# Graph convolution, temporal convolution and recurrent message passing over 16 token sequences

A Trainium2 kernel in raw Bass, and a series of changes to it. Each change is traced through the code, then its result is given.

The kernel runs three blocks over 16 samples of 1024 tokens and 256 channels, with explicit semaphores between the engines' instruction streams. `block_gcn` sends six stages of matmul jobs through eight PSUM banks, counted by `job_ready` and `job_taken`, and stores its result `res` from two slots. `block_conv` loops over samples: the vector engine normalises and splits the input and builds transformed planes, the tensor engine runs four product streams into `cps`, and `take_a`, `take_uv` and `finish` combine them in `y0` and `y1`. `Chain` orders dependent instructions on one engine by counting their completions, with a base of turn number times steps per turn. `block_message` then runs 32 half-sample turns of kernel, gate and normalisation work, with its first and last four turns outside the loop.

## The inputs

The reference program's inputs, by name, type and shape:

~~~text
x: float32 [16, 1024, 256]
adj: float32 [16, 1024, 1024]
L0_gnn_W1: float32 [5, 256, 512]
L0_gnn_b1: float32 [5, 512]
L0_gnn_W2: float32 [5, 512, 256]
L0_gnn_b2: float32 [5, 256]
L0_gnn_fusion_w: float32 [5]
L1_gnn_w_se: float32 [3, 256]
L1_gnn_b_se: float32 [3]
L1_gnn_conv1_w: float32 [256, 256, 1]
L1_gnn_bn1_g: float32 [256]
L1_gnn_bn1_b: float32 [256]
L1_gnn_bn1_m: float32 [256]
L1_gnn_bn1_v: float32 [256]
L1_gnn_conv2_w: float32 [256, 256, 17]
L1_gnn_bn2_g: float32 [256]
L1_gnn_bn2_b: float32 [256]
L1_gnn_bn2_m: float32 [256]
L1_gnn_bn2_v: float32 [256]
L1_gnn_w_msg: float32 [256, 256]
L1_gnn_b_msg: float32 [256]
L1_gnn_w_ih: float32 [768, 512]
L1_gnn_b_ih: float32 [768]
L1_gnn_w_hh: float32 [768, 256]
L1_gnn_b_hh: float32 [768]
~~~

## The kernel

This version passes the check below. Parts that the changes do not touch are left out, as marked.

~~~python
from contextlib import ExitStack
import concourse.bass as bass
import numpy as np
from concourse import mybir
F32 = mybir.dt.float32
F32R = mybir.dt.float32r
ALU = mybir.AluOpType
ACT = mybir.ActivationFunctionType
AX_X = mybir.AxisListType.X
P = 128
B, N, D = 16, 1024, 256
KB = D // P
NT = N // P
HALF = N // 2
EPS = 1e-5
ROWS0 = 13
GROUPS = [list(range(25)), list(range(9)), [0, 9, 10, 11, 12, 13, 14], [6, 7, 8, 12, 13, 14], [3, 4, 5, 9, 10, 11]]
NG = len(GROUPS)
DH = 512
EB = DH // P
PER_TILE = [4, 8, 16, 16, 16]
TILES = [(g, i) for g in range(NG) for i in range(B // PER_TILE[g])]
NTILE = len(TILES)
QB = 4
NQ = B // QB
QROWS = QB * 2 * ROWS0
TAPS, PAD = 17, 8
NJ = 6
MARGIN = 4
HW_ = MARGIN + HALF + 6
TW = MARGIN + HALF + 4
NW = NJ * 4 - 1
STREAMS = ("sum", "diff", "first", "last")
TAP_OF = {"first": 0, "sum": 1, "diff": 2, "last": 3}
def plane_of(stream, j):
    p = 3 * j - PAD + (0 if stream == "first" else 1)
    return p % 2, (p - p % 2) // 2 + MARGIN
class Chain:
    def __init__(self, eng, sem, per):
        self.eng, self.sem, self.per = eng, sem, per
    def begin(self, turn):
        self.base, self.k = turn * self.per, 0
    def step(self, ins):
        ins.then_inc(self.sem, 1)
        self.k += 1
    def wait(self):
        wait(self.eng, self.sem, self.base + self.k)
    def end(self):
        assert self.k == self.per, (self.k, self.per)
def wait(eng, sem, value):
    if isinstance(value, int) and value <= 0:
        return
    eng.wait_ge(sem, value)
def f32(ap):
    return ap.bitcast(F32)
def three(nc, out, wh, wl, xh, xl, start, stop):
    nc.tensor.matmul(out, wh, xh, start=start, stop=False)
    nc.tensor.matmul(out, wh, xl, start=False, stop=False)
    return nc.tensor.matmul(out, wl, xh, start=False, stop=stop)
def block_gcn(nc, io, wch, wcl, w1h, w1l, delta):
    with ExitStack() as ctx:
        sb = lambda n, s, dt=F32: ctx.enter_context(nc.sbuf_tensor(n, s, dt))
        sem = lambda n: ctx.enter_context(nc.semaphore(n))
# ... lines 64 to 69 left out
        w2r = sb("gcn_w2", [P, 2, EB, D])
        sel = sb("gcn_sel", [P, NQ, NG, QROWS])
        ident = sb("gcn_ident", [P, P])
        b1 = sb("gcn_b1", [P, NG, EB])
# ... lines 74 to 80 left out
        fs = sb("gcn_fs", [P, 4])
        res = sb("gcn_res", [P, 2, D])
        raw = sb("conv_raw", [P, NJ * 3, D])
        pm = sb("conv_pm", [P, NJ, D])
        raw1 = sb("conv1_raw", [P, KB, D])
        agg_flat = aggT[:, :, :, :].rearrange("p t k n -> p t (k n)")
        banks = [ctx.enter_context(nc.psum_tensor(f"gcn_ps{i}", [P, 512], F32)) for i in range(8)]
        c_loaded, x_loaded, sel_loaded = sem("c_loaded"), sem("x_loaded"), sem("sel_loaded")
        w1_loaded, w2_loaded = [sem(f"w1_loaded{i}") for i in (0, 1)], [sem(f"w2_loaded{i}") for i in (0, 1)]
        raw_loaded, raw1_loaded, raw_used = sem("raw_loaded"), sem("raw1_loaded"), sem("raw_used")
        deg_ready, pow_ready, adj_ready = sem("deg_ready"), sem("pow_ready"), sem("adj_ready")
        fmax_ready, fexp_ready, fw_ready = sem("fmax_ready"), sem("fexp_ready"), sem("fw_ready")
        job_ready, job_taken = sem("job_ready"), sem("job_taken")
        pool_chain, dve_chain = sem("pool_chain"), sem("gcn_dve_chain")
        stored = [sem(f"gcn_stored{i}") for i in (0, 1)]
        T0, T1, T2, T3, T4, T5 = (NTILE * i for i in range(6))
        last_of = {g: max(t for t, (gg, _) in enumerate(TILES) if gg == g) for g in range(NG)}
        block = ctx.enter_context(nc.Block())
        @block.sync
        def _(sp):
            for dst, src in ((ident[:, :], io["ident"]), (adj[:, :, :], io["gcn_adj"]), (fw[:, :], io["fusion_w"]),
                             (b1[:, :, :], io["gcn_b1"]), (b2[:, :, :], io["gcn_b2"])):
                sp.dma_start(dst, src).then_inc(c_loaded, 16)
            sp.dma_start(xg[:, :, :], io["gcn_x"]).then_inc(x_loaded, 16)
            for g in range(2):
                sp.dma_start(w1r[:, g, :, :], io["gcn_w1"][:, g]).then_inc(w1_loaded[g], 16)
            sp.dma_start(raw[:, :, :], io["conv2_w"][:, 0]).then_inc(raw_loaded, 16)
            for g in range(2):
                sp.dma_start(w2r[:, g, :, :], io["gcn_w2"][:, g]).then_inc(w2_loaded[g], 16)
            sp.dma_start(raw1[:, :, :], io["conv1_w"]).then_inc(raw1_loaded, 16)
            sp.dma_start(sel[:, :, :, :], io["gcn_sel"]).then_inc(sel_loaded, 16)
            for g in range(2, NG):
                wait(sp, job_ready, T2 + last_of[g - 2] + 1)
                sp.dma_start(w1r[:, g % 2, :, :], io["gcn_w1"][:, g]).then_inc(w1_loaded[g % 2], 16)
            wait(sp, raw_used, 1)
            sp.dma_start(raw[:, :, :], io["conv2_w"][:, 1]).then_inc(raw_loaded, 16)
            for g in range(2, NG):
                wait(sp, job_ready, T3 + last_of[g - 2] + 1)
                sp.dma_start(w2r[:, g % 2, :, :], io["gcn_w2"][:, g]).then_inc(w2_loaded[g % 2], 16)
            for q in range(NQ):
                wait(sp, job_taken, T5 + q + 1)
                sp.dma_start(delta[q], res[0:QROWS, q % 2, :]).then_inc(stored[q % 2], 16)
            for n in (0, 1):
                sp.wait_ge(stored[n], 16 * NQ // 2)
        @block.gpsimd
        def _(pool):
            nc.gpsimd.memset(mhalf[:, :], -0.5).then_inc(pool_chain, 1)
            nc.gpsimd.memset(ones[:, :], 1.0).then_inc(pool_chain, 1)
            pool.wait_ge(pool_chain, 2)
            pool.wait_ge(deg_ready, 1)
            nc.gpsimd.tensor_tensor(dinv[:, :], deg[:, :], mhalf[:, :], ALU.pow).then_inc(pow_ready, 1)
        @block.vector
        def _(dve):
            ch = Chain(dve, dve_chain, 0)
            ch.begin(0)
            dve.wait_ge(c_loaded, 80)
            for t in range(NTILE):
# ... lines 138 to 161 left out
            for kb in range(KB):
# ... lines 163 to 185 left out
                for r, src in ((1, g0), (2, g2)):
                    last = nc.vector.tensor_tensor(wcl[:, kb, r:NW:4, :], src,
                                                   f32(wch[:, kb, r:NW:4, :]), ALU.subtract)
                    if r == 1:
                        ch.step(last)
                last.then_inc(raw_used, 1)
            dve.wait_ge(raw1_loaded, 16)
            ch.step(nc.vector.tensor_copy(w1h[:, :, :], raw1[:, :, :]))
# ... lines 194 to 196 left out
        def _(pe):
            def job(n):
                if n >= 8:
                    pe.wait_ge(job_taken, n - 7)
                return banks[n % 8]
            pe.wait_ge(c_loaded, 80)
            for t in range(NTILE):
                ps = job(T0 + t)
                pe.wait_ge(adj_ready, t + 1)
                nc.tensor.transpose(ps[:, 0:P], adj[:, t, :], ident[:, :]).then_inc(job_ready, 1)
            pe.wait_ge(x_loaded, 16)
            for t in range(NTILE):
                ps = job(T1 + t)
                pe.wait_ge(job_taken, T0 + t + 1)
                for kb in range(KB):
                    last = nc.tensor.matmul(ps[:, kb * P:(kb + 1) * P], xg[:, t, kb * P:(kb + 1) * P], adjT[:, t, :],
                                            start=True, stop=True)
                last.then_inc(job_ready, 1)
            for t, (g, _) in enumerate(TILES):
                ps = job(T2 + t)
                pe.wait_ge(job_taken, T1 + t + 1)
                pe.wait_ge(w1_loaded[g % 2], 16 * (g // 2 + 1))
                for eb in range(EB):
                    for kb in range(KB):
                        last = nc.tensor.matmul(ps[:, eb * P:(eb + 1) * P], w1r[:, g % 2, kb, eb * P:(eb + 1) * P],
                                                aggT[:, t, kb, :], start=(kb == 0), stop=(kb == KB - 1))
                last.then_inc(job_ready, 1)
            for t, (g, _) in enumerate(TILES):
                ps = job(T3 + t)
                pe.wait_ge(job_taken, T2 + t + 1)
                pe.wait_ge(w2_loaded[g % 2], 16 * (g // 2 + 1))
                for eb in range(EB):
                    last = nc.tensor.matmul(ps[:, 0:D], hidT[:, t, eb, :], w2r[:, g % 2, eb, :],
                                            start=(eb == 0), stop=(eb == EB - 1))
                last.then_inc(job_ready, 1)
            pe.wait_ge(pool_chain, 2)
            for t, (g, _) in enumerate(TILES):
                ps = job(T4 + t)
                pe.wait_ge(job_taken, T3 + t + 1)
                nc.tensor.matmul(ps[:, 0:D], adjT[:, t, :], xg[:, t, :], start=True, stop=False)
                nc.tensor.matmul(ps[:, 0:D], ones[0:1, :], b2[0:1, g, :], start=False,
                                 stop=True).then_inc(job_ready, 1)
            pe.wait_ge(sel_loaded, 16)
            pe.wait_ge(job_taken, T5)
            for q in range(NQ):
                ps = job(T5 + q)
                for g in range(NG):
                    t = TILES.index((g, q * QB // PER_TILE[g]))
                    last = nc.tensor.matmul(ps[0:QROWS, 0:D], sel[:, q, g, :], agg_flat[:, t, :],
                                            start=(g == 0), stop=(g == NG - 1))
                last.then_inc(job_ready, 1)
        @block.scalar
        def _(act):
            act.wait_ge(c_loaded, 80)
            act.wait_ge(fmax_ready, 1)
            nc.scalar.activation(fw[:, :], fw[:, :], ACT.Exp).then_inc(fexp_ready, 1)
            def ready(n):
                act.wait_ge(job_ready, n + 1)
                return banks[n % 8]
            for t in range(NTILE):
                nc.scalar.activation(adjT[:, t, :], ready(T0 + t)[:, 0:P], ACT.Copy,
                                     scale=dinv[:, t:t + 1]).then_inc(job_taken, 1)
            for t in range(NTILE):
                nc.scalar.activation(agg_flat[:, t, :], ready(T1 + t)[:, 0:D], ACT.Copy).then_inc(job_taken, 1)
            for t, (g, _) in enumerate(TILES):
                ps = ready(T2 + t)
                for eb in range(EB):
                    last = nc.scalar.activation(hidT[:, t, eb, :], ps[:, eb * P:(eb + 1) * P], ACT.Relu,
                                                bias=b1[:, g, eb:eb + 1])
                last.then_inc(job_taken, 1)
            for t in range(NTILE):
                nc.scalar.activation(xg[:, t, :], ready(T3 + t)[:, 0:D], ACT.Copy).then_inc(job_taken, 1)
            act.wait_ge(fw_ready, 1)
            for t, (g, _) in enumerate(TILES):
                nc.scalar.activation(agg_flat[:, t, :], ready(T4 + t)[:, 0:D], ACT.Relu,
                                     scale=fw[:, g:g + 1]).then_inc(job_taken, 1)
            for q in range(NQ):
                ps = ready(T5 + q)
                if q >= 2:
                    act.wait_ge(stored[q % 2], 16 * (q // 2))
                nc.scalar.activation(res[0:QROWS, q % 2, :], ps[0:QROWS, 0:D], ACT.Copy).then_inc(job_taken, 1)
def block_conv(nc, io, wch, wcl, w1h, w1l, delta, xT, xcT):
    with ExitStack() as ctx:
        sb = lambda n, s, dt=F32: ctx.enter_context(nc.sbuf_tensor(n, s, dt))
        sem = lambda n: ctx.enter_context(nc.semaphore(n))
        xin = sb("xin", [P, NT, D])
        dl = sb("dl", [ROWS0, 2, D])
        stats = sb("stats", [P, NT, 6])
        mv = sb("mv", [P, NT, 2])
# ... lines 286 to 302 left out
        prep = [ctx.enter_context(nc.psum_tensor(f"prep{i}", [P, 512], F32)) for i in range(4)]
        cps = [ctx.enter_context(nc.psum_tensor(f"cps{i}", [P, 512], F32)) for i in range(4)]
# ... lines 305 to 311 left out
        a_taken, uv_taken, y0_taken, y1_taken = sem("a_taken"), sem("uv_taken"), sem("y0_taken"), sem("y1_taken")
        uv_chain, z_ready, xc_ready = sem("uv_chain"), sem("z_ready"), sem("xc_ready")
        x_stored, xres_loaded, xc_stored = sem("x_stored"), sem("xres_loaded"), sem("xc_stored")
        bn_chain, bn_ready, bn_pow = sem("bn_chain"), sem("bn_ready"), sem("bn_pow")
        block = ctx.enter_context(nc.Block())
        @block.sync
        def _(sp):
            sp.dma_start(ident[:, :], io["ident"]).then_inc(c_loaded, 16)
            sp.dma_start(bn[:, :, :, :], io["bn"]).then_inc(c_loaded, 16)
            def load_x(b):
                wait(sp, t_ready, b * 4)
                sp.dma_start(xin[:, :, :], io["x"][b]).then_inc(x_loaded, 16)
                wait(sp, xn_ready, b)
                sp.dma_start(dl[:, :, :], delta[b]).then_inc(d_loaded, 16)
            def store_xT(b):
                wait(sp, x32_ready, (b + 1) * 4)
                sp.dma_start(xT[b], x32[:, :, :]).then_inc(x_stored, 16)
            def load_xres(b):
                wait(sp, xc_stored, b * 16)
                wait(sp, x_stored, (b + 1) * 16)
                sp.dma_start(xres[:, :, :], xT[b]).then_inc(xres_loaded, 16)
            def store_xc(b):
                wait(sp, xc_ready, (b + 1) * 4)
                sp.dma_start(xcT[b], xres[:, :, :]).then_inc(xc_stored, 16)
            load_x(0)
            store_xT(0)
            load_x(1)
            def turn(b):
                load_xres(b)
                store_xT(b + 1)
                load_x(b + 2)
                store_xc(b)
            turn(0)
            with nc.sync.Fori(4, B + 1) as i:
                turn(i - 3)
            load_xres(B - 2)
            store_xT(B - 1)
            store_xc(B - 2)
            load_xres(B - 1)
            store_xc(B - 1)
            wait(sp, x_stored, B * 16)
            wait(sp, xc_stored, B * 16)
        @block.gpsimd
        def _(pool):
            nc.gpsimd.memset(mhalf[:, :], -0.5).then_inc(pool_chain, 1)
            nc.gpsimd.memset(eps[:, :], EPS).then_inc(pool_chain, 1)
            pool.wait_ge(pool_chain, 2)
            pool.wait_ge(bn_ready, 1)
            for i in range(2):
                nc.gpsimd.tensor_scalar(bn[:, i, 3, :], bn[:, i, 3, :], EPS, None, ALU.add).then_inc(pool_chain, 1)
                pool.wait_ge(pool_chain, 3 + i)
                nc.gpsimd.tensor_tensor(bn[:, i, 3, :], bn[:, i, 3, :], mhalf[:, 0:KB], ALU.pow).then_inc(bn_pow, 1)
            with nc.gpsimd.Fori(0, B) as b:
                pool.wait_ge(stats_ready, b + 1)
                nc.gpsimd.tensor_tensor(rstd[:, :], mv[:, :, 1], eps[:, :], ALU.add).then_inc(pool_chain, 1)
                pool.wait_ge(pool_chain, b + 5)
                nc.gpsimd.tensor_tensor(rstd[:, :], rstd[:, :], mhalf[:, :], ALU.pow).then_inc(rstd_ready, 1)
        @block.scalar
        def _(act):
            def copy_x32(b):
                wait(act, x_stored, b * 16)
                wait(act, xsplit, b * 2)
                for i in range(4):
                    act.wait_ge(t_ready, b * 4 + i + 1)
                    q, kb = divmod(i, KB)
                    nc.scalar.activation(x32[:, kb, q * HALF:(q + 1) * HALF], prep[i][:, :],
                                         ACT.Copy).then_inc(x32_ready, 1)
            def conv1_out(b):
                wait(act, planes["jump"], b)
                for i in range(4):
                    act.wait_ge(c1_ready, b * 4 + i + 1)
                    q, kb = divmod(i, KB)
                    nc.scalar.activation(h[:, kb, q, MARGIN:MARGIN + HALF], prep[i][:, :], ACT.Relu,
                                         bias=bns[:, 0, 1, kb:kb + 1],
                                         scale=bns[:, 0, 0, kb:kb + 1]).then_inc(h_ready, 1)
            def take_a(b):
                for kb in range(KB):
                    act.wait_ge(m_ready["sum"], b * 2 + kb + 1)
                    wait(act, z_ready, b * 4)
                    nc.scalar.activation(y1[:, kb, :], cps[kb][:, :], ACT.Copy).then_inc(a_taken, 1)
            def relu_out(b):
                for i in range(4):
                    q, kb = divmod(i, KB)
                    act.wait_ge(z_ready, b * 4 + i + 1)
                    part = xres[:, kb, q * HALF:(q + 1) * HALF]
                    nc.scalar.activation(part, part, ACT.Relu, bias=bns[:, 1, 1, kb:kb + 1]).then_inc(xc_ready, 1)
            act.wait_ge(bn_ready, 2)
            copy_x32(0)
            conv1_out(0)
            def turn(b):
                take_a(b)
                copy_x32(b + 1)
                conv1_out(b + 1)
                relu_out(b)
            turn(0)
            with nc.scalar.Fori(1, B - 1) as b:
                turn(b)
            take_a(B - 1)
            relu_out(B - 1)
        @block.vector
        def _(dve):
            ln = Chain(dve, ln_chain, 2)
            xs = Chain(dve, xs_chain, 2)
            pl = Chain(dve, planes_chain, 6 + 6 + 4)
            uv = Chain(dve, uv_chain, 2)
            bc = Chain(dve, bn_chain, 0)
            bc.begin(0)
            bc.step(nc.vector.memset(h[:, :, :, 0:MARGIN], 0.0))
            bc.step(nc.vector.memset(h[:, :, :, MARGIN + HALF:HW_], 0.0))
# ... lines 421 to 423 left out
            dve.wait_ge(bn_pow, 2)
            bc.step(nc.vector.tensor_tensor(bns[:, :, 0, :], bn[:, :, 0, :], bn[:, :, 3, :], ALU.mult))
            bc.wait()
            bc.step(nc.vector.tensor_tensor(bn[:, :, 2, :], bn[:, :, 2, :], bns[:, :, 0, :], ALU.mult))
            bc.wait()
            nc.vector.tensor_tensor(bns[:, :, 1, :], bn[:, :, 1, :], bn[:, :, 2, :], ALU.subtract).then_inc(bn_ready, 1)
            dve.wait_ge(bn_ready, 2)
            def layer_norm(b):
                ln.begin(b)
                wait(dve, stats_ready, b)
                dve.wait_ge(x_loaded, (b + 1) * 16)
                dve.wait_ge(d_loaded, (b + 1) * 16)
                rows = xin[0:ROWS0, 0:NT:NT // 2, :]
                ln.step(nc.vector.tensor_tensor(rows, rows, dl[:, :, :], ALU.add))
                ln.wait()
                for t in range(NT):
                    last = nc.vector.bn_stats(stats[:, t, :], xin[:, t, :])
                ln.step(last)
                ln.wait()
                wait(dve, rstd_ready, b)
                wait(dve, xn_ready, b)
                nc.vector.memset(held[:, :], 0.0)
                for t in range(NT):
                    last = nc.vector.bn_aggr(mv[:, t, :], stats[:, t, :])
                last.then_inc(stats_ready, 1)
                dve.wait_ge(rstd_ready, b + 1)
                for t in range(NT):
                    last = nc.vector.tensor_scalar(xin[:, t, :], xin[:, t, :], mv[:, t, 0:1], rstd[:, t:t + 1],
                                                   ALU.subtract, ALU.mult)
                last.then_inc(xn_ready, 1)
                ln.end()
            def split_x(b):
                xs.begin(b)
                for q in range(2):
                    dve.wait_ge(x32_ready, b * 4 + 2 * q + 2)
                    wait(dve, c1_ready, b * 4 + 2 * q)
                    part = x32[:, :, q * HALF:(q + 1) * HALF]
                    xs.step(nc.vector.tensor_copy(xh[:, :, :], part))
                    xs.wait()
                    nc.vector.tensor_tensor(xl[:, :, :], part, f32(xh[:, :, :]), ALU.subtract).then_inc(xsplit, 1)
                xs.end()
            def transform(b, kind):
                for kb in range(KB):
# ... lines 467 to 470 left out
                    elif kind == "sum":
                        pl.step(nc.vector.tensor_tensor(t[:, 0, :], e[:, 0:TW], o[:, 0:TW], ALU.add))
                        pl.step(nc.vector.tensor_tensor(t[:, 1, :], o[:, 0:TW], e[:, 1:TW + 1], ALU.add))
                    else:
                        pl.step(nc.vector.tensor_tensor(t[:, 0, :], o[:, 0:TW], e[:, 0:TW], ALU.subtract))
                        pl.step(nc.vector.tensor_tensor(t[:, 1, :], e[:, 1:TW + 1], o[:, 0:TW], ALU.subtract))
# ... lines 477 to 481 left out
            def transforms_first(b):
                pl.begin(b)
                dve.wait_ge(h_ready, (b + 1) * 4)
                wait(dve, planes["jump"], b)
                wait(dve, m_ready["sum"], b * 2)
                transform(b, "sum")
                wait(dve, m_ready["diff"], b * 2)
                dve.wait_ge(planes["sum"], b + 1)
                transform(b, "diff")
            def transform_last(b):
                wait(dve, m_ready["last"], b * 2)
                dve.wait_ge(planes["diff"], b + 1)
                transform(b, "jump")
                pl.end()
            def take_uv(b):
                uv.begin(b)
                wait(dve, z_ready, b * 4)
                for kb in range(KB):
                    dve.wait_ge(m_ready["diff"], b * 2 + kb + 1)
                    dve.wait_ge(a_taken, b * 2 + kb + 1)
                    uv.step(nc.vector.tensor_tensor(y0[:, kb, :], y1[:, kb, :], cps[2 + kb][:, :], ALU.add))
                    uv.wait()
                    nc.vector.tensor_tensor(y1[:, kb, :], y1[:, kb, :], cps[2 + kb][:, :],
                                            ALU.subtract).then_inc(uv_taken, 1)
            def finish(b, y, stream, op, taken, q):
                if q == 0:
                    dve.wait_ge(xres_loaded, (b + 1) * 16)
                uv.wait()
                dve.wait_ge(uv_taken, (b + 1) * 2)
                for kb in range(KB):
                    dve.wait_ge(m_ready[stream], b * 2 + kb + 1)
                    nc.vector.tensor_tensor(y[:, kb, :], y[:, kb, :], cps[2 * q + kb][:, :], op).then_inc(taken, 1)
                    dve.wait_ge(taken, b * 2 + kb + 1)
                    part = xres[:, kb, q * HALF:(q + 1) * HALF]
                    nc.vector.scalar_tensor_tensor(part, y[:, kb, :], bns[:, 1, 0, kb:kb + 1], part,
                                                   ALU.mult, ALU.add).then_inc(z_ready, 1)
            layer_norm(0)
            split_x(0)
            transforms_first(0)
            transform_last(0)
            def turn(b):
                layer_norm(b + 1)
                split_x(b + 1)
                take_uv(b)
                transforms_first(b + 1)
                finish(b, y0, "first", ALU.add, y0_taken, 0)
                finish(b, y1, "last", ALU.subtract, y1_taken, 1)
                uv.end()
                transform_last(b + 1)
            turn(0)
            with nc.vector.Fori(1, B - 1) as b:
                turn(b)
            take_uv(B - 1)
            finish(B - 1, y0, "first", ALU.add, y0_taken, 0)
            finish(B - 1, y1, "last", ALU.subtract, y1_taken, 1)
        @block.tensor
        def _(pe):
            def transposes(b):
                pe.wait_ge(xn_ready, b + 1)
                wait(pe, h_ready, b * 4)
                for i in range(4):
                    q, kb = divmod(i, KB)
                    for t in range(4):
                        last = nc.tensor.transpose(prep[i][:, t * P:(t + 1) * P],
                                                   xin[:, 4 * q + t, kb * P:(kb + 1) * P], ident[:, :])
                    last.then_inc(t_ready, 1)
            def conv1(b):
                pe.wait_ge(x32_ready, (b + 1) * 4)
                for q in range(2):
                    pe.wait_ge(xsplit, b * 2 + q + 1)
                    for ob in range(KB):
                        for kb in range(KB):
                            o = slice(ob * P, (ob + 1) * P)
                            last = three(nc, prep[2 * q + ob][:, :], w1h[:, kb, o], w1l[:, kb, o],
                                         xh[:, kb, :], xl[:, kb, :], kb == 0, kb == KB - 1)
                        last.then_inc(c1_ready, 1)
            def stream(b, s):
                kind = s if s in ("sum", "diff") else "jump"
                pe.wait_ge(planes[kind], b + 1)
                taps = NJ - (s == "last")
                for ob in range(KB):
                    if s == "sum":
                        wait(pe, y0_taken, b * 2)
                    elif s == "diff":
                        wait(pe, y1_taken, b * 2)
                    elif s == "first":
                        pe.wait_ge(a_taken, b * 2 + ob + 1)
                    else:
                        pe.wait_ge(uv_taken, b * 2 + ob + 1)
                    bank = cps[(0 if s in ("sum", "first") else 2) + ob]
                    o = slice(ob * P, (ob + 1) * P)
                    for j in range(taps):
                        par, c = plane_of(s, j)
                        w = 4 * j + TAP_OF[s]
                        for kb in range(KB):
                            last = three(nc, bank[:, :], wch[:, kb, w, o], wcl[:, kb, w, o],
                                         th[kind][:, kb, par, c:c + HALF], tl[kind][:, kb, par, c:c + HALF],
                                         j == 0 and kb == 0, j == taps - 1 and kb == KB - 1)
                    last.then_inc(m_ready[s], 1)
            pe.wait_ge(c_loaded, 32)
            transposes(0)
            conv1(0)
            def turn(b):
                stream(b, "sum")
                transposes(b + 1)
                stream(b, "diff")
                conv1(b + 1)
                stream(b, "first")
                stream(b, "last")
            turn(0)
            with nc.tensor.Fori(1, B - 1) as b:
                turn(b)
            for s in STREAMS:
                stream(B - 1, s)
KR = 16
S_ROWS = 12
UV_ROWS = [((2, 0, 0), (1, 0, 0))] * 3 + [((2, 0, 0), (0, 1, 0))] * 3 + [((0, 2, 0), (1, 0, 0))] * 3 \
    + [((0, 2, 0), (0, 1, 0))] * 3 + [((-1, 0, 0), (0, 0, 1)), ((0, -1, 0), (0, 0, 1)),
                                      ((0, 0, -1), (1, 0, 0)), ((0, 0, -1), (0, 1, 0))]
MB = N // P
NC = 2 * B
PIECE = 2
ASLOTS, ESLOTS = 4, 2
GATE_ORDER = [(k, d) for d in range(KB) for k in ("r", "ghn", "z", "gin")]
def block_message(nc, io, xT, xcT):
    with ExitStack() as ctx:
        sb = lambda n, s, dt=F32: ctx.enter_context(nc.sbuf_tensor(n, s, dt))
        sem = lambda n: ctx.enter_context(nc.semaphore(n))
# ... lines 610 to 613 left out
        with ExitStack() as stage:
            pairs = []
            for n, (hi, lo) in {"w_ih": (wih_h, wih_l), "w_hh": (whh_h, whh_l), "w_msg": (wm_h, wm_l),
                                "w_se": (ws_h, ws_l)}.items():
                raw = stage.enter_context(nc.sbuf_tensor(f"raw_{n}", list(hi.shape), F32))
# ... lines 619 to 622 left out
            def _(sp):
                for raw, _, _, src, loaded in pairs:
                    sp.dma_start(raw[:, :, :], src).then_inc(loaded, 16)
            @block.scalar
            def _(act):
                for raw, hi, _, _, loaded in pairs:
                    act.wait_ge(loaded, 16)
                    nc.scalar.activation(hi[:, :, :], raw[:, :, :], ACT.Copy).then_inc(hi_ready, 1)
            @block.vector
            def _(dve):
                for n, (raw, hi, lo, _, loaded) in enumerate(pairs):
                    dve.wait_ge(loaded, 16)
                    dve.wait_ge(hi_ready, n + 1)
                    nc.vector.tensor_tensor(lo[:, :, :], raw[:, :, :], f32(hi[:, :, :]), ALU.subtract)
# ... lines 637 to 668 left out
        ps = lambda n: ctx.enter_context(nc.psum_tensor(n, [P, 512], F32))
# ... lines 670 to 690 left out
        def whole(fori, run, drain):
            def pair(c, b):
                for i in range(4):
                    run(c + i, b + i // 2, i % 2, i // 2)
            pair(0, 0)
            with fori(0, B // 2 - 2) as it:
                pair(it * 4 + 4, it * 2 + 2)
            pair(NC - 4, B - 2)
            drain(NC)
        def known(c, low=0, high=10 ** 9):
            return not isinstance(c, int) or low <= c <= high
        @block.sync
        def _(sp):
            for dst, src in ((ident[:, :], io["ident"]), (sq_w[:, :], io["sq_w"]), (bse[:, :], io["b_se"]),
                             (uvc[:, :, :], io["uvc"]), (bmsg32[:, :], io["b_msg"]), (bmsg_c[:, :], io["bmsg_c"]),
                             (gb[:, :, :], io["gb"])):
                sp.dma_start(dst, src).then_inc(c_loaded, 16)
            def load_xst(b):
                for q in range(2):
                    wait(sp, xlo_ready, b * 2 - 1 + q)
                    sp.dma_start(xst[:, q, :, :], xT[b][:, :, q * HALF:(q + 1) * HALF]).then_inc(xst_loaded[q], 16)
            def load_mask(c, b, q, j):
                wait(sp, a_ready, c * MB + PIECE * (j - 1))
                sp.dma_start(msk[j % 2][:, :, :],
                             io["adjT"][b, q][:, j * PIECE:(j + 1) * PIECE, :]).then_inc(mask_loaded[j % 2], 16)
            def load_xg(g, b, q):
                wait(sp, tail_ready, g * 2)
                sp.dma_start(xg[:, :, :], xT[b][:, :, q * HALF:(q + 1) * HALF]).then_inc(xg_loaded, 16)
            load_xst(0)
            load_mask(0, 0, 0, 0)
            load_mask(0, 0, 0, 1)
            def run(c, b, q, odd):
                wait(sp, xclo_ready, c)
                sp.dma_start(xc[:, :, :], xcT[b][:, :, q * HALF:(q + 1) * HALF]).then_inc(xc_loaded, 16)
                if q == 0 and known(b, 0, B - 2):
                    load_xst(b + 1)
                load_mask(c, b, q, 2)
                if known(c, 1):
                    load_xg(c - 1, b - 1 + q, 1 - q)
                load_mask(c, b, q, 3)
                if known(c, 0, NC - 2):
                    load_mask(c + 1, b + q, 1 - q, 0)
                    load_mask(c + 1, b + q, 1 - q, 1)
            def drain(c):
                load_xg(c - 1, B - 1, 1)
            whole(nc.sync.Fori, run, drain)
        @block.gpsimd
        def _(pool):
            nc.gpsimd.memset(mhalf[:, :], -0.5).then_inc(pool_chain, 1)
            nc.gpsimd.memset(eps[:, :], EPS).then_inc(pool_chain, 1)
            pool.wait_ge(pool_chain, 2)
            def low_x(b, odd):
                for q in range(2):
                    pool.wait_ge(xhi_ready, b * 2 + q + 1)
                    cols = slice(q * HALF, (q + 1) * HALF)
                    nc.gpsimd.tensor_tensor(xl[odd][:, :, cols], xst[:, q, :, :], f32(xh[odd][:, :, cols]),
                                            ALU.subtract).then_inc(xlo_ready, 1)
            def norm(g):
                pool.wait_ge(ln_stats, g + 1)
                nc.gpsimd.tensor_tensor(rstd[:, :], mv[:, :, 1], eps[:, :], ALU.add).then_inc(pool_chain, 1)
                pool.wait_ge(pool_chain, g + 3)
                nc.gpsimd.tensor_tensor(rstd[:, :], rstd[:, :], mhalf[:, :], ALU.pow).then_inc(ln_rstd, 1)
            def run(c, b, q, odd):
                if q == 1 and known(b, 0, B - 2):
                    low_x(b + 1, 1 - odd)
                pool.wait_ge(xchi_ready, c + 1)
                nc.gpsimd.tensor_tensor(xcl[q][:, :, :], xc[:, :, :], f32(xch[q][:, :, :]),
                                        ALU.subtract).then_inc(xclo_ready, 1)
                if known(c, 2):
                    norm(c - 2)
            def drain(c):
                norm(c - 2)
                norm(c - 1)
            low_x(0, 0)
            whole(nc.gpsimd.Fori, run, drain)
        @block.scalar
        def _(act):
            def high_x(b, odd, q):
                act.wait_ge(xst_loaded[q], (b + 1) * 16)
                wait(act, gate_ready, (b * 2 - 2) * 8)
                cols = slice(q * HALF, (q + 1) * HALF)
                nc.scalar.activation(xh[odd][:, :, cols], xst[:, q, :, :], ACT.Copy).then_inc(xhi_ready, 1)
# ... lines 773 to 778 left out
            def kernel_exp(n, k):
                act.wait_ge(dist_ready, n + 1)
                wait(act, alo_ready, n - 1)
                nc.scalar.activation(ee[k % ESLOTS][:, :], dbank[k % 2][:, :], ACT.Exp).then_inc(exp_ready, 1)
            def kernel_hi(n, k):
                act.wait_ge(a_ready, n + 1)
                wait(act, a_used, n - 3)
                nc.scalar.activation(ah[k % ASLOTS][:, :], ee[k % ESLOTS][:, :], ACT.Copy).then_inc(ahi_ready, 1)
# ... lines 787 to 807 left out
            def store_out(g, b, q):
                act.wait_ge(out_ready, g + 1)
                act.dma_start(io["out"][b][:, 4 * q:4 * q + 4, :], res[:, :, :]).then_inc(out_stored, 16)
            act.wait_ge(init_done, 1)
            high_x(0, 0, 0)
# ... lines 813 to 847 left out
            def drain(c):
# ... lines 849 to 851 left out
                    gate(c - 1, k)
                store_out(c - 2, B - 1, 0)
                take_back(c - 1, 0)
                take_back(c - 1, 1)
                store_out(c - 1, B - 1, 1)
                act.wait_ge(out_stored, 16 * NC)
            whole(nc.scalar.Fori, run, drain)
        @block.vector
        def _(dve):
            tails = Chain(dve, tail_chain, 3)
            ln = Chain(dve, ln_chain, 1)
            uvch = Chain(dve, uv_chain, 11)
            ini = Chain(dve, init_chain, 0)
            ini.begin(0)
            ini.step(nc.vector.memset(f32(mgl[0:2, 0, 0:P]), 1.0))
            dve.wait_ge(c_loaded, 7 * 16)
            ini.wait()
            ini.step(nc.vector.tensor_copy(ones[:, :], f32(mgl[0:2, 0, 0:P])))
            ini.step(nc.vector.tensor_copy(bmsg[:, :], bmsg32[:, :]))
# ... lines 871 to 884 left out
            def full_rows(b):
                for q in range(2):
                    dve.wait_ge(sq_ready, b * 2 + q + 1)
                    nc.vector.tensor_tensor(ss[q][:, :], ss[q][:, :], gbank[2 + q][0:KR, :],
                                            ALU.add).then_inc(f_taken, 1)
# ... lines 890 to 919 left out
            def kernel_lo(n, k):
                dve.wait_ge(ahi_ready, n + 1)
                nc.vector.tensor_tensor(al[k % ASLOTS][:, :], ee[k % ESLOTS][:, :], f32(ah[k % ASLOTS][:, :]),
                                        ALU.subtract).then_inc(alo_ready, 1)
            def gate(g, k):
# ... lines 925 to 929 left out
                elif kind == "z":
                    dve.wait_ge(tanh_ready, g * 4 + 2 * d + 2)
                    nc.vector.tensor_scalar(gz[:, :], gz[:, :], 0.5, 0.5, ALU.mult, ALU.add).then_inc(z_ready, 1)
                elif kind == "ghn":
                    dve.wait_ge(gate_ready, g * 8 + k + 1)
                    dve.wait_ge(r_ready, g * 2 + d + 1)
                    wait(dve, tail_ready, g * 2 + d)
                    nc.vector.scalar_tensor_tensor(gq[:, :], bank, gb[:, 1, 4 + d:5 + d], gr[:, :],
                                                   ALU.add, ALU.mult).then_inc(ghn_taken, 1)
                else:
                    dve.wait_ge(gate_ready, g * 8 + k + 1)
                    dve.wait_ge(ghn_taken, g * 2 + d + 1)
                    nc.vector.tensor_tensor(gq[:, :], gq[:, :], bank, ALU.add).then_inc(gin_taken, 1)
            def tail(g, d):
                tails.begin(g * 2 + d)
                if d == 0:
                    dve.wait_ge(xg_loaded, (g + 1) * 16)
                    wait(dve, back_ready, g * 2)
                dve.wait_ge(cand_ready, g * 2 + d + 1)
                dve.wait_ge(z_ready, g * 2 + d + 1)
                q = gq[:, :]
                tails.step(nc.vector.tensor_tensor(q, xg[:, d, :], gn[:, :], ALU.subtract))
                tails.wait()
                tails.step(nc.vector.tensor_tensor(q, q, gz[:, :], ALU.mult))
                tails.wait()
                tails.step(nc.vector.tensor_tensor(q, q, gn[:, :], ALU.add))
                tails.wait()
                nc.vector.tensor_tensor(outT[:, d, :], q, xg[:, d, :], ALU.add).then_inc(tail_ready, 1)
                tails.end()
            def norm_stats(g):
                dve.wait_ge(back_taken, g * 2 + 2)
                wait(dve, ln_stats, g)
                for t in range(4):
                    last = nc.vector.bn_stats(stats[:, t, :], res[:, t, :])
                ln.begin(g)
                ln.step(last)
                ln.wait()
                ln.end()
                wait(dve, ln_rstd, g)
                wait(dve, out_ready, g)
                nc.vector.memset(held[:, :], 0.0)
                for t in range(4):
                    last = nc.vector.bn_aggr(mv[:, t, :], stats[:, t, :])
                last.then_inc(ln_stats, 1)
            def norm_apply(g):
                dve.wait_ge(ln_rstd, g + 1)
                for t in range(4):
                    last = nc.vector.tensor_scalar(res[:, t, :], res[:, t, :], mv[:, t, 0:1], rstd[:, t:t + 1],
                                                   ALU.subtract, ALU.mult)
                last.then_inc(out_ready, 1)
# ... lines 980 to 1052 left out
            def dist(n, k, q):
                wait(pe, exp_ready, n - 1)
                nc.tensor.matmul(dbank[k % 2][:, :], uu[:, k * P:(k + 1) * P], vv[:, q * HALF:(q + 1) * HALF],
                                 start=True, stop=True).then_inc(dist_ready, 1)
# ... lines 1057 to 1176 left out
def program(nc, io):
    xT = nc.dram_tensor("xT_scratch", [B, P, KB, N], F32, kind="Internal").ap()
    xcT = nc.dram_tensor("xcT_scratch", [B, P, KB, N], F32, kind="Internal").ap()
    delta = nc.dram_tensor("delta_scratch", [B, 2, ROWS0, D], F32, kind="Internal").ap()
    with ExitStack() as ctx:
        sb = lambda n, s: ctx.enter_context(nc.sbuf_tensor(n, s, F32R))
# ... lines 1183 to 1187 left out
def blocks_first(w):
    k, n = w.shape
    return w.reshape(k // P, P, n).transpose(1, 0, 2)
def columns(v):
    return np.moveaxis(v.reshape(*v.shape[:-1], -1, P), -1, 0)
def lay_out(a):
    def tokens(t, axis):
        even, odd = (np.take(t, range(s, N, 2), axis=axis) for s in (0, 1))
        return np.concatenate([even, odd], axis=axis)
# ... lines 1197 to 1240 left out
def kernel(**inputs):
# ... lines 1242 to 1245 left out
    io = {n: nc.dram_tensor(f"in_{n}", v.shape, mybir.dt.from_np(v.dtype), kind="ExternalInput").ap()
          for n, v in arrays.items()}
    io["out"] = nc.dram_tensor("out_0", (B, P, NT, D), F32, kind="ExternalOutput").ap()
# ... lines 1249 to 1252 left out
~~~

## The check

Each version is built for the chip and then run in the instruction-level simulator with its race detector on. The run must end, and the outputs must be finite and agree with the reference within bounds. A version can fail by a data race (a PSUM bank conflict among them), a semaphore race, a deadlock, NaN or inf, wrong values, a read of memory that it has not written, or a refusal by the build. The simulator fills memory that was never written with NaN and refuses most reads of bytes that still belong to an earlier tile.

## Change 1, to the kernel above

~~~diff
--- before.py
+++ after.py
@@ -336,14 +336,12 @@
             load_x(0)
             store_xT(0)
             load_x(1)
-            def turn(b):
+            with nc.sync.Fori(3, B + 1) as i:
+                b = i - 3
                 load_xres(b)
                 store_xT(b + 1)
                 load_x(b + 2)
                 store_xc(b)
-            turn(0)
-            with nc.sync.Fori(4, B + 1) as i:
-                turn(i - 3)
             load_xres(B - 2)
             store_xT(B - 1)
             store_xc(B - 2)
@@ -398,14 +396,11 @@
             act.wait_ge(bn_ready, 2)
             copy_x32(0)
             conv1_out(0)
-            def turn(b):
+            with nc.scalar.Fori(0, B - 1) as b:
                 take_a(b)
                 copy_x32(b + 1)
                 conv1_out(b + 1)
                 relu_out(b)
-            turn(0)
-            with nc.scalar.Fori(1, B - 1) as b:
-                turn(b)
             take_a(B - 1)
             relu_out(B - 1)
         @block.vector
@@ -440,8 +435,6 @@
                     last = nc.vector.bn_stats(stats[:, t, :], xin[:, t, :])
                 ln.step(last)
                 ln.wait()
-                wait(dve, rstd_ready, b)
-                wait(dve, xn_ready, b)
                 nc.vector.memset(held[:, :], 0.0)
                 for t in range(NT):
                     last = nc.vector.bn_aggr(mv[:, t, :], stats[:, t, :])
@@ -495,7 +488,6 @@
                 pl.end()
             def take_uv(b):
                 uv.begin(b)
-                wait(dve, z_ready, b * 4)
                 for kb in range(KB):
                     dve.wait_ge(m_ready["diff"], b * 2 + kb + 1)
                     dve.wait_ge(a_taken, b * 2 + kb + 1)
@@ -519,7 +511,7 @@
             split_x(0)
             transforms_first(0)
             transform_last(0)
-            def turn(b):
+            with nc.vector.Fori(0, B - 1) as b:
                 layer_norm(b + 1)
                 split_x(b + 1)
                 take_uv(b)
@@ -528,9 +520,6 @@
                 finish(b, y1, "last", ALU.subtract, y1_taken, 1)
                 uv.end()
                 transform_last(b + 1)
-            turn(0)
-            with nc.vector.Fori(1, B - 1) as b:
-                turn(b)
             take_uv(B - 1)
             finish(B - 1, y0, "first", ALU.add, y0_taken, 0)
             finish(B - 1, y1, "last", ALU.subtract, y1_taken, 1)
@@ -581,16 +570,13 @@
             pe.wait_ge(c_loaded, 32)
             transposes(0)
             conv1(0)
-            def turn(b):
+            with nc.tensor.Fori(0, B - 1) as b:
                 stream(b, "sum")
                 transposes(b + 1)
                 stream(b, "diff")
                 conv1(b + 1)
                 stream(b, "first")
                 stream(b, "last")
-            turn(0)
-            with nc.tensor.Fori(1, B - 1) as b:
-                turn(b)
             for s in STREAMS:
                 stream(B - 1, s)
 KR = 16
~~~

The change folds each peeled first turn of `block_conv` into its engine's `Fori` and removes the `rstd_ready` and `xn_ready` waits from `layer_norm` and the `z_ready` wait from `take_uv`. Two things are to be checked: whether `bn_aggr` overwrites `mv` only after all its earlier readers finish, and whether `take_uv` writes `y0` and `y1` only after the previous `finish` has read them.

`mv` has two readers: Pool's add of `mv[:, :, 1]` and `eps`, and the eight `tensor_scalar` instructions. Call b-1 of `layer_norm` passed `dve.wait_ge(rstd_ready, b + 1)`, there a wait for b, before scaling, and Pool raises `rstd_ready` from a power that first awaits its add on `pool_chain`. The scalings end in `xn_ready`. Sync loads `dl` for sample b behind `wait(sp, xn_ready, b)`, and call b runs `dve.wait_ge(d_loaded, (b + 1) * 16)` ahead of `bn_aggr`. Both readers have finished.

Each `finish` raises `z_ready` twice, from the `scalar_tensor_tensor` that reads `y` last, so four times per sample. ACT's `take_a(b)` holds `wait(act, z_ready, b * 4)` before it writes `y1` and raises `a_taken`. `take_uv` writes `y0` and `y1` only behind `dve.wait_ge(a_taken, b * 2 + kb + 1)`, so all 4b reads are over.

Sync's `Fori(3, B + 1)` gives 14 turns, b = 0 to 13; the other three folded loops take 15. At b = 0 waits such as `y0_taken` at `b * 2` ask for zero and pass at once.

Verdict: it passes the check.

Result: the version passed the check.

## Change 2, on top of change 1

~~~diff
--- before.py
+++ after.py
@@ -425,7 +425,6 @@
             dve.wait_ge(bn_ready, 2)
             def layer_norm(b):
                 ln.begin(b)
-                wait(dve, stats_ready, b)
                 dve.wait_ge(x_loaded, (b + 1) * 16)
                 dve.wait_ge(d_loaded, (b + 1) * 16)
                 rows = xin[0:ROWS0, 0:NT:NT // 2, :]
@@ -488,6 +487,7 @@
                 pl.end()
             def take_uv(b):
                 uv.begin(b)
+                wait(dve, z_ready, b * 4)
                 for kb in range(KB):
                     dve.wait_ge(m_ready["diff"], b * 2 + kb + 1)
                     dve.wait_ge(a_taken, b * 2 + kb + 1)
~~~

The change removes the `stats_ready` wait at the head of `layer_norm` and puts a `z_ready` wait back at the start of `take_uv`. Two things are to be checked: whether `bn_stats` writes `stats` only after the previous turn's `bn_aggr` has finished reading it, and whether the `z_ready` count that `take_uv` awaits is reached by instructions issued before it.

`stats` is read by eight `bn_aggr` instructions, and the last of them raises `stats_ready`. Pool runs `pool.wait_ge(stats_ready, b + 1)` before its add, awaits `pool_chain` at `b + 5` (four increments from the set-up, then one per turn), and raises `rstd_ready` from the power. The vector engine passes `dve.wait_ge(rstd_ready, b + 1)` before it scales sample b. The queue is a strict FIFO by the Trainium skill's page "PSUM — Partial Sum Buffer", so the next `bn_stats` is issued behind that wait. The removed wait asked for a count that had already been seen.

`z_ready` rises four times per sample, two `kb` in each of two `finish` calls. In the vector stream `take_uv(b)` stands after both `finish` calls of every sample below b, so exactly 4b increments come from instructions issued earlier, whose own waits the queue has already passed.

With b a register at zero, the wait asks for 0 and passes. The closing `take_uv(B - 1)` asks for 60, which is 15 loop turns of four. No circle forms.

Verdict: it passes the check.

Result: the version passed the check.

## Change 3, on top of change 1

~~~diff
--- before.py
+++ after.py
@@ -44,13 +44,22 @@
         ins.then_inc(self.sem, 1)
         self.k += 1
     def wait(self):
-        wait(self.eng, self.sem, self.base + self.k)
+        self.eng.wait_ge(self.sem, self.base + self.k)
+    def wait_apart(self):
+        wait_apart(self.eng, self.sem, self.base + self.k)
     def end(self):
         assert self.k == self.per, (self.k, self.per)
 def wait(eng, sem, value):
     if isinstance(value, int) and value <= 0:
         return
     eng.wait_ge(sem, value)
+def wait_apart(eng, sem, value):
+    if isinstance(value, int):
+        wait(eng, sem, value)
+    else:
+        value = eng.snap(value)
+        eng.wait_ge(sem, 0)
+        eng.wait_ge(sem, value)
 def f32(ap):
     return ap.bitcast(F32)
 def three(nc, out, wh, wl, xh, xl, start, stop):
@@ -91,8 +100,7 @@
         deg_ready, pow_ready, adj_ready = sem("deg_ready"), sem("pow_ready"), sem("adj_ready")
         fmax_ready, fexp_ready, fw_ready = sem("fmax_ready"), sem("fexp_ready"), sem("fw_ready")
         job_ready, job_taken = sem("job_ready"), sem("job_taken")
-        pool_chain, dve_chain = sem("pool_chain"), sem("gcn_dve_chain")
-        stored = [sem(f"gcn_stored{i}") for i in (0, 1)]
+        pool_chain, dve_chain, stored = sem("pool_chain"), sem("gcn_dve_chain"), sem("gcn_stored")
         T0, T1, T2, T3, T4, T5 = (NTILE * i for i in range(6))
         last_of = {g: max(t for t, (gg, _) in enumerate(TILES) if gg == g) for g in range(NG)}
         block = ctx.enter_context(nc.Block())
@@ -110,18 +118,17 @@
             sp.dma_start(raw1[:, :, :], io["conv1_w"]).then_inc(raw1_loaded, 16)
             sp.dma_start(sel[:, :, :, :], io["gcn_sel"]).then_inc(sel_loaded, 16)
             for g in range(2, NG):
-                wait(sp, job_ready, T2 + last_of[g - 2] + 1)
+                wait_apart(sp, job_ready, T2 + last_of[g - 2] + 1)
                 sp.dma_start(w1r[:, g % 2, :, :], io["gcn_w1"][:, g]).then_inc(w1_loaded[g % 2], 16)
-            wait(sp, raw_used, 1)
+            wait_apart(sp, raw_used, 1)
             sp.dma_start(raw[:, :, :], io["conv2_w"][:, 1]).then_inc(raw_loaded, 16)
             for g in range(2, NG):
-                wait(sp, job_ready, T3 + last_of[g - 2] + 1)
+                wait_apart(sp, job_ready, T3 + last_of[g - 2] + 1)
                 sp.dma_start(w2r[:, g % 2, :, :], io["gcn_w2"][:, g]).then_inc(w2_loaded[g % 2], 16)
             for q in range(NQ):
-                wait(sp, job_taken, T5 + q + 1)
-                sp.dma_start(delta[q], res[0:QROWS, q % 2, :]).then_inc(stored[q % 2], 16)
-            for n in (0, 1):
-                sp.wait_ge(stored[n], 16 * NQ // 2)
+                wait_apart(sp, job_taken, T5 + q + 1)
+                sp.dma_start(delta[q], res[0:QROWS, q % 2, :]).then_inc(stored, 16)
+            wait_apart(sp, stored, 16 * NQ)
         @block.gpsimd
         def _(pool):
             nc.gpsimd.memset(mhalf[:, :], -0.5).then_inc(pool_chain, 1)
@@ -273,7 +280,7 @@
             for q in range(NQ):
                 ps = ready(T5 + q)
                 if q >= 2:
-                    act.wait_ge(stored[q % 2], 16 * (q // 2))
+                    act.wait_ge(stored, 16 * (q - 1))
                 nc.scalar.activation(res[0:QROWS, q % 2, :], ps[0:QROWS, 0:D], ACT.Copy).then_inc(job_taken, 1)
 def block_conv(nc, io, wch, wcl, w1h, w1l, delta, xT, xcT):
     with ExitStack() as ctx:
@@ -435,6 +442,8 @@
                     last = nc.vector.bn_stats(stats[:, t, :], xin[:, t, :])
                 ln.step(last)
                 ln.wait()
+                wait(dve, rstd_ready, b)
+                wait(dve, xn_ready, b)
                 nc.vector.memset(held[:, :], 0.0)
                 for t in range(NT):
                     last = nc.vector.bn_aggr(mv[:, t, :], stats[:, t, :])
@@ -488,6 +497,7 @@
                 pl.end()
             def take_uv(b):
                 uv.begin(b)
+                wait(dve, z_ready, b * 4)
                 for kb in range(KB):
                     dve.wait_ge(m_ready["diff"], b * 2 + kb + 1)
                     dve.wait_ge(a_taken, b * 2 + kb + 1)
~~~

The change adds `wait_apart`, makes `Chain.wait` call `wait_ge` directly, merges the two `gcn_stored` semaphores into one `stored`, and restores three waits in `block_conv`. Two things are to be checked: whether `stored` at `16 * (q - 1)` proves that the store from slot `q % 2` of `res` has landed, and whether the restored waits can all be met when `b` is a loop register.

`res` has two slots. ACT fills slot `q % 2` and raises `job_taken`; sync stores that slot after `wait_apart(sp, job_taken, T5 + q + 1)`, which for an integer is plain `wait`. No line in that sync loop awaits `stored`, and ACT's guard begins at `if q >= 2:`. The stores for q = 0 and q = 1 can therefore be in flight together, each adding 16 to the same semaphore.

At q = 2 ACT waits for `16 * (q - 1)`, which is 16, and then rewrites slot 0. The Trainium skill's page "DMA: Bandwidth & Descriptors" states that up to 16 engines finish a DMA independently and that completion is not FIFO per issuing engine. The 16 can come from parts of both stores while slot 0 is still being read. At q = 3 stores 0 and 2 can supply part of the 32 in place of store 1.

The restored waits are reachable: earlier calls supply b counts of `rstd_ready` and `xn_ready` and 4b of `z_ready`. The merged `stored` names no slot, so the wait is a semaphore race, on the chip too.

Verdict: it fails with a semaphore race.

Result: the version failed with a semaphore race.

~~~text
SemaphoreRace: Activation (I-593) waits for semaphore $120 gcn_stored >= 16, which can be met by SP (I-80) (incremented it to 16) and also by SP (I-82) (incremented it to 32): on hardware the wait may pass after either.
~~~
